# A change to a kernel

A Trainium2 kernel in raw Bass. Each change is traced through the code before it is run; then its result is given, and at the end why.

## The inputs

From the reference program:

~~~python
kernel_name = 'mk_gnn_preln_d1_gnn_r8_1869bc'
_drawn_inputs = setup_inputs
def setup_inputs(seed: int=0):
    np.random.seed(seed)
    _w = jnp.asarray
    def _rec_inputs():
        import jax
        import jax.numpy as jnp
        _gk = jax.random.key(seed)
        x = -0.0001006 + 1 * jax.random.normal(jax.random.fold_in(_gk, 1), (6250, 96), jnp.float32)
        src = jax.random.randint(jax.random.fold_in(_gk, 2), (200000,), 0, 6250, jnp.int32)
        dst = jnp.minimum((6250 * jax.random.uniform(jax.random.fold_in(_gk, 3), (200000,)) ** 2.0).astype(jnp.int32), 49999)
        _o = jnp.argsort(dst, stable=True)
        src = src[_o]
        dst = dst[_o]
        edge_attr_32 = 0.000196303 + 1.00016 * jax.random.normal(jax.random.fold_in(_gk, 11), (200000, 32), jnp.float32)
        return (x, src, dst, edge_attr_32)
    x, src, dst, edge_attr_32 = _rec_inputs()
    def _L0_gnn_setup():
        import jax, jax.numpy as jnp
        import numpy as np
        N, E = (6250, 100000)
        DIN = DOUT = 96
        DE = 32
        def _egnn_conv(x, src, dst, edge_attr, W_msg, W_edge, W_root, b):
            msg = x[src] @ W_msg + edge_attr @ W_edge
            agg = jax.ops.segment_max(msg, dst, num_segments=x.shape[0])
            agg = jnp.where(jnp.isneginf(agg), 0.0, agg)
            return agg + x @ W_root + b
        key = jax.random.key(seed)
        ks = jax.random.split(key, 10)
        rn = lambda k, sh, sc: jax.random.normal(k, sh, jnp.float32) * sc
        return {'X': rn(ks[0], (N, DIN), 1.0), 'edge_index': jax.random.randint(ks[1], (2, E), 0, N, jnp.int32), 'edge_attr': rn(ks[2], (E, DE), 1.0), 'W1_msg': rn(ks[3], (DIN, DOUT), DIN ** (-0.5)), 'W1_edge': rn(ks[4], (DE, DOUT), DE ** (-0.5)), 'W1_root': rn(ks[5], (DIN, DOUT), DIN ** (-0.5)), 'b1': jnp.zeros((DOUT,), jnp.float32), 'W2_msg': rn(ks[6], (DOUT, DOUT), DOUT ** (-0.5)), 'W2_edge': rn(ks[7], (DE, DOUT), DE ** (-0.5)), 'W2_root': rn(ks[8], (DOUT, DOUT), DOUT ** (-0.5)), 'b2': jnp.zeros((DOUT,), jnp.float32)}
    _L0_gnn_all = _L0_gnn_setup()
    _L0_gnn_in = {k: v for k, v in _L0_gnn_all.items() if k in ('W1_msg', 'W1_edge', 'W1_root', 'b1', 'W2_msg', 'W2_edge', 'W2_root', 'b2')}
    del _L0_gnn_all
    return {'x': x, 'src': src, 'dst': dst, 'edge_attr_32': edge_attr_32, 'L0_gnn_W1_msg': _L0_gnn_in['W1_msg'], 'L0_gnn_W1_edge': _L0_gnn_in['W1_edge'], 'L0_gnn_W1_root': _L0_gnn_in['W1_root'], 'L0_gnn_b1': _L0_gnn_in['b1'], 'L0_gnn_W2_msg': _L0_gnn_in['W2_msg'], 'L0_gnn_W2_edge': _L0_gnn_in['W2_edge'], 'L0_gnn_W2_root': _L0_gnn_in['W2_root'], 'L0_gnn_b2': _L0_gnn_in['b2']}
def setup_inputs(seed=0):
    import zlib
    import numpy as np
    out = dict(_drawn_inputs(seed))
    spreads = {'L0_gnn_b1': (0.0, 0.295), 'L0_gnn_b2': (0.0, 0.429)}
    factors = {}
    for name, (base, spread) in spreads.items():
        noise = np.random.default_rng([zlib.crc32(name.encode()), seed]).standard_normal(out[name].shape)
        drawn = base * np.exp(spread * noise) if base else spread * noise
        out[name] = jnp.asarray(drawn.astype(out[name].dtype))
    for name, factor in factors.items():
        out[name] = (out[name] * factor).astype(out[name].dtype)
    return out
~~~

## The kernel

This version passes the check below. Parts that the changes do not touch are left out, as marked.

~~~python
import concourse.bass as bass
from concourse import mybir
from contextlib import ExitStack
P = 128
N_NODES, N_EDGES, D, DE = 6250, 200000, 96, 32
NODE_CHUNK = 5
NODE_CHUNKS = 10
NODE_TILES = NODE_CHUNK * NODE_CHUNKS
NODE_ROWS = P * NODE_TILES
GROUP = 4
CHUNK_GROUPS = 7
CHUNK = GROUP * CHUNK_GROUPS
CHUNKS = 56
STEPS = CHUNK * CHUNKS
EDGE_ROWS = P * STEPS
ROUNDS = CHUNKS // 2
GROUPS = STEPS // GROUP
# ... lines 18 to 30 stand in the diff
    maxima_runs = maxima[0:EDGE_ROWS, :].rearrange("(p t) d -> p (t d)", p=P)
    y_runs = y_table.rearrange("(p k) d -> p (k d)", p=P)
    with ExitStack() as ctx:
        def sb(name, shape, dt=fp32):
# ... lines 35 to 54 stand in the diff
        signs = sb("signs", [P, SEARCH_COLS])
        row_f = sb("row_f", [P, SEARCH_COLS])
        row_i = sb("row_i", [P, SEARCH_COLS], i32)
        in_row = sb("in_row", [P, SEARCH_COLS])
        ends = sb("ends", [P, SEARCH_COLS])
        has_edges = sb("has_edges", [P, NODE_TILES])
        agg_row_f = sb("agg_row_f", [P, NODE_TILES])
        agg_row = sb("agg_row", [P, NODE_TILES], i32)
        agg_idx = sb("agg_idx", [P, 2, NODE_CHUNK], i32)
        agg = sb("agg", [P, 2, NODE_CHUNK * D])
# ... lines 65 to 72 stand in the diff
        w_edge_sb = sb("w_edge_sb", [P, 2, GROUP * D])
        bias_sb = sb("bias_sb", [P, 2, D])
        zero_row = sb("zero_row", [1, D])
        zero_state = sb("zero_state", [P, D])
        run_base_i = sb("run_base_i", [P, 1], i32)
        run_base = sb("run_base", [P, 1])
        dst_first = sb("dst_first", [P, 1])
        first_len = sb("first_len", [P, 1])
        goes_on = sb("goes_on", [P, 1])
        carry_cut = sb("carry_cut", [P, 1])
        one_segment = sb("one_segment", [P, 1])
        through = sb("through", [P, 1])
        through_cut = sb("through_cut", [P, D])
        through_cutT = sb("through_cutT", [D, P])
        patch_row_f = sb("patch_row_f", [P, 1])
        patch_row = sb("patch_row", [P, 1], i32)
        carryT = sb("carryT", [D, P + 1])
        patch_in = sb("patch_in", [P, D])
        patched = sb("patched", [P, D])
# ... lines 92 to 98 stand in the diff
        lastT_ps = psum[0:D, 3584:3584 + P]
        carry_ps = psum[:, 3584 + P:3584 + P + D]
        x_in = sem("x_in")
        ident_zeroed = sem("ident_zeroed")
        ident_ready = sem("ident_ready")
        blocks_zeroed = sem("blocks_zeroed")
        w_in = sem("w_in")
        zero_ready = sem("zero_ready")
        zero_stored = sem("zero_stored")
        search_in = sem("search_in")
        dst_in = sem("dst_in")
        pool_chain = sem("pool_chain")
        mids_ready = sem("mids_ready")
        signs_ready = sem("signs_ready")
        rows_found = sem("rows_found")
        rows_in = [sem(f"rows_in{b}") for b in range(SEARCH_COLS // SEARCH_BATCH)]
# ... lines 115 to 122 left out
        throughT_copied = sem("throughT_copied")
        patch_row_ready = sem("patch_row_ready")
        h_ready = sem("h_ready")
        hT_ready = sem("hT_ready")
        hT_copied = sem("hT_copied")
        node_ready = sem("node_ready")
        y_copied = sem("y_copied")
        y_stored = [sem("y_stored0"), sem("y_stored1")]
# ... lines 131 to 133 left out
        gathered = [sem(f"gathered{s}") for s in range(2 * CHUNK_GROUPS)]
        edge_ready = sem("edge_ready")
        same_ready = sem("same_ready")
        cut_ready = sem("cut_ready")
        msg_ready = sem("msg_ready")
        steps_done = sem("steps_done")
        maxima_stored = [sem("maxima_stored0"), sem("maxima_stored1")]
        lastT_ready = sem("lastT_ready")
        carryT_ready = sem("carryT_ready")
        carry_ready = sem("carry_ready")
        patch_in_ready = sem("patch_in_ready")
        patched_ready = sem("patched_ready")
# ... lines 146 to 153 stand in the diff
        def rounds(eng, layer, body):
            if layer == 0:
                body(0, 0)
                with eng.Fori(1, ROUNDS) as i:
                    body(i, i)
            else:
                with eng.Fori(0, ROUNDS) as i:
                    body(i, i + ROUNDS)
        def node_rounds(eng, stage, body):
            n = NODE_CHUNKS // 2
            if stage == 0:
                body(0, 0)
                with eng.Fori(1, n) as i:
                    body(i, i)
            else:
                with eng.Fori(0, n) as i:
                    body(i, i + n * stage)
        def past(n):
            return not (isinstance(n, int) and n < 1)
        def ring_chunk(half):
            return ring[:, half * CHUNK * D:(half + 1) * CHUNK * D]
        def ring_group(slot):
            return ring[:, slot * GROUP * D:(slot + 1) * GROUP * D]
        def ring_step(slot, j):
            at = (slot * GROUP + j) * D
            return ring[:, at:at + D]
# ... lines 180 to 186 stand in the diff
            sp.wait_ge(blocks_zeroed, 1)
            for layer in range(2):
# ... lines 189 to 200 stand in the diff
                                 .rearrange("a p c -> (a p) c")).then_inc(meta_in[half], 16)
                    if past(m):
                        sp.wait_ge(edge_ready, CHUNK_GROUPS * (2 * m + half - 1))
                    sp.dma_start(ea[:, half, :], ea_t[bass.ds(2 * i + half, 1), :, :]
# ... lines 205 to 217 stand in the diff
        def _(pool):
            links = [0]
            def link(ins):
                links[0] += 1
                ins.then_inc(pool_chain, 1)
                pool.wait_ge(pool_chain, links[0])
            link(pool.iota(node_id_i[:, :], pattern=[[1, SEARCH_COLS]], base=-1, channel_multiplier=NODE_TILES))
            link(pool.tensor_copy(node_id[:, :], node_id_i[:, :]))
# ... lines 226 to 231 stand in the diff
            pool.wait_ge(ident_zeroed, 1)
            pool.affine_select(out=ident[:, :], in_=ident[:, :], compare_op=ALU.not_equal, fill=1.0,
                               base=0, pattern=[[-1, P]], channel_multiplier=1).then_inc(ident_ready, 1)
            for b in range(SEARCH_COLS // SEARCH_BATCH):
                cols = slice(b * SEARCH_BATCH, (b + 1) * SEARCH_BATCH)
                pool.wait_ge(signs_ready, (b + 1) * SEARCH_BATCH)
                pool.tensor_scalar(row_f[:, cols], signs[:, cols], 0.5, SEARCH / 2,
                                   ALU.mult, ALU.add).then_inc(rows_found, 1)
                pool.wait_ge(rows_found, 2 * b + 1)
                pool.tensor_copy(row_i[:, cols], row_f[:, cols]).then_inc(rows_found, 1)
                pool.wait_ge(rows_found, 2 * b + 2)
                for k in range(b * SEARCH_BATCH, (b + 1) * SEARCH_BATCH):
                    pool.indirect_dma_start(
                        out=rows_sb[:, k, :], out_offset=None, in_=dst_rows[:, :],
                        in_offset=bass.IndirectOffsetOnAxis(ap=row_i[:, k:k + 1], axis=0),
                    ).then_inc(rows_in[b], 16)
            def gather_edges(layer):
                for half in range(2):
                    pool.wait_ge(y_stored[half], 16 * (NODE_CHUNKS // 2) * (layer + 1))
                def gather_round(i, m):
                    for half in range(2):
                        pool.wait_ge(meta_in[half], 16 * (m + 1))
                        if past(m):
                            pool.wait_ge(maxima_stored[half], 16 * m)
                            pool.wait_ge(steps_done, GROUP * (CHUNK_GROUPS * (2 * m + half - 1) + 1))
                        pool.nop(nofuse=True)
# ... lines 258 to 263 stand in the diff
                                    in_offset=bass.IndirectOffsetOnAxis(ap=meta_sb[:, half, t:t + 1], axis=0),
                                ).then_inc(gathered[slot], 16)
                rounds(pool, layer, gather_round)
            def patch_runs(layer):
                for half in range(2):
                    pool.wait_ge(maxima_stored[half], 16 * ROUNDS * (layer + 1))
                pool.wait_ge(patch_row_ready, 1)
                if layer:
                    pool.wait_ge(patch_stored, 16 * layer)
                pool.indirect_dma_start(
                    out=patch_in[:, :], out_offset=None, in_=maxima[:, :],
                    in_offset=bass.IndirectOffsetOnAxis(ap=patch_row[:, 0:1], axis=0),
                ).then_inc(patch_in_ready, 16)
                pool.wait_ge(patched_ready, layer + 1)
                pool.indirect_dma_start(
                    out=maxima[:, :], out_offset=bass.IndirectOffsetOnAxis(ap=patch_row[:, 0:1], axis=0),
# ... lines 280 to 282 left out
            def gather_aggregates(layer):
                pool.wait_ge(agg_rows_ready, 1)
                pool.wait_ge(zero_stored, 16)
                def agg_round(i, m):
                    n = m - NODE_CHUNKS // 2
                    for half in range(2):
                        wait_free(n, half)
                        pool.tensor_copy(agg_idx[:, half, :],
                                         agg_row[:, bass.ds((2 * i + half) * NODE_CHUNK, NODE_CHUNK)]
                                         ).then_inc(idx_ready, 1)
                        pool.wait_ge(idx_ready, 2 * n + half + 1)
                        pool.nop(nofuse=True)
                        for k in range(NODE_CHUNK):
                            pool.indirect_dma_start(
                                out=agg[:, half, k * D:(k + 1) * D], out_offset=None, in_=maxima[:, :],
                                in_offset=bass.IndirectOffsetOnAxis(ap=agg_idx[:, half, k:k + 1], axis=0),
# ... lines 299 to 305 stand in the diff
                    with pool.Fori(1, r) as i:
                        agg_round(i, i + r)
                else:
                    with pool.Fori(0, r) as i:
                        agg_round(i, i + 2 * r)
            for layer in range(2):
                gather_edges(layer)
                patch_runs(layer)
                gather_aggregates(layer)
        @block.scalar
        def _(act):
            act.wait_ge(search_in, 16)
            act.wait_ge(mids_ready, 1)
            for k in range(SEARCH_COLS):
                if k >= 2:
                    act.wait_ge(signs_ready, k - 1)
                nc.scalar.activation(junk_act[:, k % 2, :], row_last_sb[:, :], ACT.Sign, scale=-1.0,
                                     bias=node_mid[:, k:k + 1], accum_out=signs[:, k:k + 1]).then_inc(signs_ready, 1)
                if k == SEARCH_BATCH:
                    act.wait_ge(centred, 1)
                    nc.scalar.activation(squares, root_sb[:, :], ACT.Square).then_inc(squared, 1)
            act.wait_ge(var_ready, 1)
# ... lines 328 to 333 stand in the diff
                        n = 2 * m + half
# ... lines 335 to 352 stand in the diff
                rounds(act, layer, store_round)
            for layer in range(2):
                node_copies(layer)
                store_maxima(layer)
            for half in range(2):
                act.wait_ge(maxima_stored[half], 16 * ROUNDS * 2)
        @block.vector
        def _(dve):
            links = [0]
            def link(ins):
                links[0] += 1
                ins.then_inc(dve_chain, 1)
                dve.wait_ge(dve_chain, links[0])
            def tiles(ap):
                return ap.rearrange("p (k c) -> p k c", c=D)
            def per_tile(ap, n=NODE_TILES):
# ... lines 369 to 377 stand in the diff
            nc.vector.tensor_scalar(var, var, 1.0 / D, EPS, ALU.mult, ALU.add).then_inc(var_ready, 1)
# ... lines 379 to 387 stand in the diff
            link(nc.vector.tensor_scalar(one_segment[:, :], first_len[:, :], float(STEPS), None, ALU.is_equal))
            link(nc.vector.tensor_tensor(through[:, :], goes_on[:, :], one_segment[:, :], ALU.mult))
            link(nc.vector.tensor_scalar(through[:, :], through[:, :], -1.0, BIG, ALU.add, ALU.mult))
            nc.vector.tensor_copy(through_cut[:, :], through[:, 0:1].to_broadcast((P, D))).then_inc(through_ready, 1)
            link(nc.vector.scalar_tensor_tensor(patch_row_f[:, :], first_len[:, :], -1.0, run_base[:, :],
                                                ALU.add, ALU.add))
            nc.vector.tensor_copy(patch_row[:, :], patch_row_f[:, :]).then_inc(patch_row_ready, 1)
            link(nc.vector.memset(carryT[:, 0:1], 0.0))
            link(nc.vector.memset(zero_state[:, :], 0.0))
            def root_terms(stage, i, m):
                for half in range(2):
                    dve.wait_ge(node_ready, 2 * m + half + 1)
                    nc.vector.tensor_tensor(
                        tiles(root_sb[:, bass.ds((2 * i + half) * (NODE_CHUNK * D), NODE_CHUNK * D)]),
# ... lines 402 to 407 stand in the diff
                        dve.wait_ge(hT_ready, 2 * m + half - 1)
                    nc.vector.scalar_tensor_tensor(
                        tiles(h[:, half, :]),
                        tiles(root_sb[:, bass.ds((2 * i + half) * (NODE_CHUNK * D), NODE_CHUNK * D)]), 0.0,
# ... lines 412 to 417 stand in the diff
                        dve.wait_ge(rows_in[k // SEARCH_BATCH], 16 * SEARCH_BATCH)
                    ins = nc.vector.tensor_scalar(junk_dve[:, 0:SEARCH], rows_sb[:, k, :], node_id[:, k:k + 1],
                                                  0.0, ALU.is_le, ALU.add, accum_out=in_row[:, k:k + 1])
                    link(ins)
                link(nc.vector.scalar_tensor_tensor(ends[:, :], row_f[:, :], float(SEARCH), in_row[:, :],
                                                    ALU.mult, ALU.add))
                link(nc.vector.tensor_tensor(has_edges[:, :], ends[:, 1:], ends[:, 0:NODE_TILES], ALU.is_gt))
                link(nc.vector.scalar_tensor_tensor(agg_row_f[:, :], ends[:, 1:], -1.0 - EDGE_ROWS,
                                                    has_edges[:, :], ALU.add, ALU.mult))
                link(nc.vector.tensor_scalar(agg_row_f[:, :], agg_row_f[:, :], float(EDGE_ROWS), None, ALU.add))
                nc.vector.tensor_copy(agg_row[:, :], agg_row_f[:, :]).then_inc(agg_rows_ready, 1)
            def reduce_edges(layer):
                def edge_round(i, m):
                    for half in range(2):
                        dve.wait_ge(meta_in[half], 16 * (m + 1))
                        nc.vector.tensor_tensor(same[:, half, :], meta_sb[:, half, CHUNK:2 * CHUNK],
                                                meta_sb[:, half, CHUNK + 1:META], ALU.is_equal).then_inc(same_ready, 1)
                        dve.wait_ge(same_ready, 2 * m + half + 1)
                        nc.vector.tensor_scalar(cut[:, half, :], same[:, half, :], -1.0, BIG,
                                                ALU.add, ALU.mult).then_inc(cut_ready, 1)
                        dve.wait_ge(cut_ready, 2 * m + half + 1)
# ... lines 439 to 448 stand in the diff
                                prev = ring_step(0, before % (2 * CHUNK))
                                if past(GROUP * n + j):
                                    dve.wait_ge(steps_done, GROUP * n + j)
                                else:
# ... lines 453 to 459 stand in the diff
                dve.wait_ge(throughT_copied, 1)
                nc.vector.tensor_tensor_scan(carryT[:, 1:P + 1], through_cutT[:, :], lastT_ps, 0.0,
                                             ALU.add, ALU.max).then_inc(carryT_ready, 1)
                dve.wait_ge(carry_ready, layer + 1)
                dve.wait_ge(patch_in_ready, 16 * (layer + 1))
                nc.vector.scalar_tensor_tensor(patched[:, :], carry_ps, carry_cut[:, 0:1], patch_in[:, :],
                                               ALU.add, ALU.max).then_inc(patched_ready, 1)
            def update(stage):
                def update_round(i, m):
                    n = m - NODE_CHUNKS // 2
                    for half in range(2):
# ... lines 471 to 494 stand in the diff
                    with dve.Fori(1, r) as i:
                        update_round(i, i + 2 * r)
                else:
# ... lines 498 to 503 stand in the diff
            reduce_edges(1)
            carry_runs(1)
            update(2)
        @block.tensor
        def _(pe):
            pe.wait_ge(ident_ready, 1)
# ... lines 510 to 526 stand in the diff
                            pe.wait_ge(root_stored, n - 1)
                        for k in range(NODE_CHUNK):
                            for term in range(2):
                                last = nc.tensor.matmul(
                                    node_ps(half, term)[:, k * D:(k + 1) * D], hT[:, half, k * P:(k + 1) * P],
                                    w_node_sb[:, stage, term * D:(term + 1) * D], start=True, stop=True)
                        last.then_inc(node_ready, 1)
                node_rounds(pe, stage, product_round)
            def edge_products(layer):
# ... lines 536 to 550 stand in the diff
                if layer:
                    pe.wait_ge(patched_ready, layer)
                nc.tensor.transpose(lastT_ps, ring_step(2 * CHUNK_GROUPS - 1, GROUP - 1),
                                    ident[:, :]).then_inc(lastT_ready, 1)
                pe.wait_ge(carryT_ready, layer + 1)
                nc.tensor.transpose(carry_ps, carryT[:, 0:P], ident[0:D, 0:D]).then_inc(carry_ready, 1)
                pe.wait_ge(patched_ready, layer + 1)
            for layer in range(2):
                node_products(layer)
                edge_products(layer)
                carry_transposes(layer)
def kernel(**inputs):
    import numpy as np
    import concourse.bacc as bacc
    from concourse.bass_utils import run_bass_kernel_spmd
    def get(name):
        return np.asarray(inputs[name])
    x = np.zeros((NODE_ROWS, D), np.float32)
    x[:N_NODES] = get("x")
    src = np.zeros(EDGE_ROWS, np.int32)
    src[:N_EDGES] = get("src")
    dst = np.full(EDGE_ROWS, NODE_ROWS, np.int32)
    dst[:N_EDGES] = get("dst")
    ea = np.zeros((EDGE_ROWS, DE), np.float32)
    ea[:N_EDGES] = get("edge_attr_32")
    before = np.full(EDGE_ROWS, -1, np.int32)
    before.reshape(P, STEPS)[:, 1:] = dst.reshape(P, STEPS)[:, :-1]
    prev_last = np.full((P, 1), -1, np.int32)
    prev_last[1:, 0] = dst.reshape(P, STEPS)[:-1, -1]
    by_chunk = lambda a: a.reshape(P, CHUNKS, CHUNK).transpose(1, 0, 2)
# ... lines 581 to 589 stand in the diff
        "dst_rows": dst_rows,
        "row_last": dst_rows[:, -1].reshape(1, SEARCH),
        "w_node1": np.concatenate([get("L0_gnn_W1_msg"), get("L0_gnn_W1_root")], axis=1),
        "w_node2": np.concatenate([get("L0_gnn_W2_msg"), get("L0_gnn_W2_root")], axis=1),
        "w_edge1": get("L0_gnn_W1_edge"),
        "w_edge2": get("L0_gnn_W2_edge"),
        "bias1": get("L0_gnn_b1").reshape(1, D),
        "bias2": get("L0_gnn_b2").reshape(1, D),
    }
    arrays = {name: np.ascontiguousarray(a) for name, a in arrays.items()}
    nc = bacc.Bacc("TRN2", target_bir_lowering=False, num_devices=1)
# ... lines 601 to 607 stand in the diff
    return r.results[0]["out"][:N_NODES]
~~~

## The check

Each version is built for the chip and then run in the instruction-level simulator with its race detector on. The run must end, and the outputs must be finite and agree with the reference within bounds. A version can fail by a data race, a semaphore race, a deadlock, NaN or inf, wrong values, a read of memory that it has not written, or a refusal by the build. The simulator fills memory that was never written with NaN and refuses most reads of bytes that still belong to an earlier tile.

## Change 1, to the kernel above

~~~diff
--- before.py
+++ after.py
@@ -18,13 +18,15 @@
 SEARCH = 448
 SEARCH_COLS = NODE_TILES + 1
 SEARCH_BATCH = 17
+HOT = {1: 3, 3: 3, 5: 3}
+HOTS = len(HOT)
 META = 2 * CHUNK + 1
 assert SEARCH * SEARCH == EDGE_ROWS and SEARCH_COLS % SEARCH_BATCH == 0
 BIG = 3.4e38
 EPS = 1e-5
 SLOPE = 0.01
-def build(nc, x, meta, ea_t, dst_runs, prev_last, dst_rows, row_last, w_nodes, w_edges, biases, out):
-    fp32, i32 = mybir.dt.float32, mybir.dt.int32
+def build(nc, x, meta, hot_src, ea_t, dst_runs, prev_last, dst_rows, row_last, w_nodes, w_edges, biases, out):
+    fp32, bf16, i32 = mybir.dt.float32, mybir.dt.bfloat16, mybir.dt.int32
     ALU, ACT, AX = mybir.AluOpType, mybir.ActivationFunctionType, mybir.AxisListType
     y_table = nc.dram_tensor("y_table", (NODE_ROWS, D), fp32, kind="Internal").ap()
     maxima = nc.dram_tensor("maxima", (EDGE_ROWS + 1, D), fp32, kind="Internal").ap()
@@ -35,20 +37,32 @@
             return ctx.enter_context(nc.sbuf_tensor(name, shape, dt))
         def sem(name):
             return ctx.enter_context(nc.semaphore(name))
-        x_sb = sb("x_sb", [P, NODE_TILES * D])
         root_sb = sb("root_sb", [P, NODE_TILES * D])
         ring = sb("ring", [P, 2 * CHUNK * D])
-        squares = ring[:, 0:NODE_TILES * D]
+        x_sb = ring[:, 0:NODE_TILES * D]
+        squares = x_sb
         ea = sb("ea", [P, 2, CHUNK_GROUPS * P])
         meta_sb = sb("meta_sb", [P, 2, META], i32)
         same = sb("same", [P, 2, CHUNK])
         cut = sb("cut", [P, 2, CHUNK])
-        dst_sb = sb("dst_sb", [P, STEPS], i32)
+        y_parts = sb("y_parts", [P, 3, NODE_TILES * D], bf16)
+        dst_sb = y_parts[:, 0, 0:2 * STEPS].bitcast(i32)
+        dst_junk = y_parts[:, 1, 0:STEPS]
         prev_sb = sb("prev_sb", [P, 1], i32)
-        rows_sb = sb("rows_sb", [P, SEARCH_COLS, SEARCH], i32)
+        search_space = sb("search_space", [P, SEARCH_COLS * SEARCH], i32)
+        rows_sb = search_space[:, :].rearrange("p (k c) -> p k c", c=SEARCH)
+        wide = search_space[:, 0:(HOTS + 1) * NODE_TILES * P // 2].bitcast(bf16).rearrange(
+            "p (q k e) -> p q k e", k=NODE_TILES, e=P)
+        tile_no = wide[:, HOTS, :, :]
+        tile_row_i = sb("tile_row_i", [P, NODE_TILES], i32)
+        tile_row = sb("tile_row", [P, NODE_TILES], bf16)
+        hot_sb = sb("hot_sb", [P, 2, HOTS * P], i32)
+        hot_tile = sb("hot_tile", [P, 2, HOTS * P], bf16)
+        minus_base = sb("minus_base", [P, 1])
+        rest = sb("rest", [P, 2, NODE_CHUNK * D])
         row_last_sb = sb("row_last_sb", [P, SEARCH], i32)
         junk_act = sb("junk_act", [P, 2, SEARCH], mybir.dt.bfloat16)
-        junk_dve = sb("junk_dve", [P, STEPS], mybir.dt.bfloat16)
+        junk_dve = sb("junk_dve", [P, SEARCH], bf16)
         node_id_i = sb("node_id_i", [P, SEARCH_COLS], i32)
         node_id = sb("node_id", [P, SEARCH_COLS])
         node_mid = sb("node_mid", [P, SEARCH_COLS])
@@ -65,8 +79,8 @@
         h = sb("h", [P, 2, NODE_CHUNK * D])
         hT = sb("hT", [D, 2, NODE_CHUNK * P])
         y_sb = sb("y_sb", [P, 2, NODE_CHUNK * D])
-        pre = sb("pre", [P, 2, NODE_CHUNK * D])
-        res = sb("res", [P, 2, NODE_CHUNK * D])
+        x_again = rest
+        res = y_sb
         stats = sb("stats", [P, 4, NODE_TILES])
         ident = sb("ident", [P, P])
         w_node_sb = sb("w_node_sb", [D, 2, 2 * D])
@@ -92,7 +106,8 @@
         psum = ctx.enter_context(nc.psum_tensor("psum", [P, 8 * 512], fp32))
         def edge_bank(g):
             return psum[:, 512 * g:512 * g + GROUP * D]
-        hT_ps = psum[0:D, 0:NODE_CHUNK * P]
+        def hT_ps(half):
+            return psum[0:D, 3072 * half:3072 * half + NODE_CHUNK * P]
         def node_ps(half, term):
             bank = 2 + 2 * half + term
             return psum[:, 512 * bank:512 * bank + NODE_CHUNK * D]
@@ -146,8 +161,16 @@
         patch_stored = sem("patch_stored")
         idx_ready = sem("idx_ready")
         agg_in = [sem("agg_in0"), sem("agg_in1")]
-        pre_ready = sem("pre_ready")
-        act_ready = sem("act_ready")
+        updated = sem("updated")
+        x_again_in = [sem("x_again_in0"), sem("x_again_in1")]
+        hot_in = [sem("hot_in0"), sem("hot_in1")]
+        hot_tile_ready = sem("hot_tile_ready")
+        onehot_ready = sem("onehot_ready")
+        y_hi_ready = sem("y_hi_ready")
+        rest_ready = sem("rest_ready")
+        y_mid_ready = sem("y_mid_ready")
+        y_parts_ready = sem("y_parts_ready")
+        sum_ready = sem("sum_ready")
         res_ready = sem("res_ready")
         out_stored = [sem("out_stored0"), sem("out_stored1")]
         block = ctx.enter_context(nc.Block())
@@ -180,7 +203,7 @@
         @block.sync
         def _(sp):
             sp.dma_start(row_last_sb[:, :], row_last.to_broadcast((P, SEARCH))).then_inc(search_in, 16)
-            sp.dma_start(x_sb[:, :], x.rearrange("(p k) d -> p (k d)", p=P)).then_inc(x_in, 16)
+            sp.dma_start(x_sb, x.rearrange("(p k) d -> p (k d)", p=P)).then_inc(x_in, 16)
             for layer in range(2):
                 sp.dma_start(w_node_sb[:, layer, :], w_nodes[layer]).then_inc(w_in, 16)
                 sp.dma_start(bias_sb[:, layer, :], biases[layer].to_broadcast((P, D))).then_inc(w_in, 16)
@@ -189,12 +212,19 @@
                 for j in range(GROUP):
                     sp.dma_start(w_edge_sb[j * DE:(j + 1) * DE, layer, j * D:(j + 1) * D],
                                  w_edges[layer]).then_inc(w_in, 16)
-            sp.dma_start(dst_sb[:, :], dst_runs).then_inc(dst_in, 16)
+            sp.dma_start(dst_sb, dst_runs).then_inc(dst_in, 16)
             sp.dma_start(prev_sb[:, :], prev_last).then_inc(dst_in, 16)
             sp.wait_ge(zero_ready, 1)
             sp.dma_start(maxima[EDGE_ROWS:EDGE_ROWS + 1, :], zero_row[:, :]).then_inc(zero_stored, 16)
+            def load_hot(c, half):
+                sp.dma_start(hot_sb[:, half, :], hot_src[c, :, :].rearrange("a b c -> (a b) c")
+                             .to_broadcast((P, HOTS * P))).then_inc(hot_in[half], 16)
+            load_hot(slice(0, 1), 0)
             def load_round(i, m):
                 for half in range(2):
+                    if past(m):
+                        sp.wait_ge(hot_tile_ready, 2 * m + half)
+                    load_hot(bass.ds(2 * i + half + 1, 1), 1 - half)
                     if past(m):
                         sp.wait_ge(steps_done, GROUP * CHUNK_GROUPS * (2 * m + half - 1))
                     sp.dma_start(meta_sb[:, half, :], meta[bass.ds(2 * i + half, 1), :, :]
@@ -205,13 +235,23 @@
                                  .rearrange("a p c -> (a p) c")).then_inc(ea_in[half], 16)
             rounds(sp, 0, load_round)
             rounds(sp, 1, load_round)
+            x_runs = x.rearrange("(p k) d -> p (k d)", p=P)
             out_runs = out.rearrange("(p k) d -> p (k d)", p=P)
+            sp.wait_ge(y_parts_ready, 2 * NODE_CHUNKS)
             def store_round(i, m):
+                for half in range(2):
+                    if past(i):
+                        sp.wait_ge(res_ready, 2 * i + half - 1)
+                    sp.dma_start(x_again[:, half, :],
+                                 x_runs[:, bass.ds((2 * i + half) * (NODE_CHUNK * D), NODE_CHUNK * D)]
+                                 ).then_inc(x_again_in[half], 16)
                 for half in range(2):
                     sp.wait_ge(res_ready, 2 * i + half + 1)
                     sp.dma_start(out_runs[:, bass.ds((2 * i + half) * (NODE_CHUNK * D), NODE_CHUNK * D)],
                                  res[:, half, :]).then_inc(out_stored[half], 16)
-            node_rounds(sp, 2, store_round)
+            store_round(0, 0)
+            with sp.Fori(1, NODE_CHUNKS // 2) as i:
+                store_round(i, i)
             for half in range(2):
                 sp.wait_ge(out_stored[half], 16 * (NODE_CHUNKS // 2))
         @block.gpsimd
@@ -226,6 +266,9 @@
             pool.tensor_scalar(node_mid[:, :], node_id[:, :], 0.5, None, ALU.add).then_inc(mids_ready, 1)
             link(pool.iota(run_base_i[:, :], pattern=[[0, 1]], base=0, channel_multiplier=STEPS))
             pool.tensor_copy(run_base[:, :], run_base_i[:, :]).then_inc(mids_ready, 1)
+            pool.tensor_scalar(minus_base[:, :], node_id[:, 0:1], 1.0, -1.0, ALU.add, ALU.mult).then_inc(mids_ready, 1)
+            link(pool.iota(tile_row_i[:, :], pattern=[[1, NODE_TILES]], base=0, channel_multiplier=0))
+            pool.tensor_copy(tile_row[:, :], tile_row_i[:, :]).then_inc(mids_ready, 1)
             pool.memset(w_edge_sb[:, :, :], 0.0).then_inc(blocks_zeroed, 1)
             pool.memset(zero_row[:, :], 0.0).then_inc(zero_ready, 1)
             pool.memset(ident[:, :], 0.0).then_inc(ident_zeroed, 1)
@@ -258,6 +301,8 @@
                         for g in range(CHUNK_GROUPS):
                             slot = half * CHUNK_GROUPS + g
                             for j in range(GROUP):
+                                if HOT.get(g) == j:
+                                    continue
                                 t = g * GROUP + j
                                 pool.indirect_dma_start(
                                     out=ring_step(slot, j), out_offset=None, in_=y_table[:, :],
@@ -299,7 +344,7 @@
                             ).then_inc(agg_in[half], 16)
                 def wait_free(n, half):
                     if past(n):
-                        pool.wait_ge(pre_ready, 2 * n + half - 1)
+                        pool.wait_ge(updated, 2 * n + half - 1)
                 r = NODE_CHUNKS // 2
                 if layer == 0:
                     agg_round(0, r)
@@ -328,6 +373,12 @@
             nc.scalar.activation(stats[:, 2, :], stats[:, 1, :], ACT.Sqrt).then_inc(std_ready, 1)
             act.wait_ge(throughT_ready, 1)
             nc.scalar.copy(through_cutT[:, :], lastT_ps).then_inc(throughT_copied, 1)
+            act.wait_ge(mids_ready, 3)
+            def place_hot(half):
+                nc.scalar.activation(hot_tile[:, half, :], hot_sb[:, half, :], ACT.Identity,
+                                     bias=minus_base[:, 0:1]).then_inc(hot_tile_ready, 1)
+            act.wait_ge(hot_in[0], 16)
+            place_hot(0)
             def node_copies(stage):
                 def copy_round(i, m):
                     for half in range(2):
@@ -335,18 +386,26 @@
                         act.wait_ge(hT_ready, n + 1)
                         if past(m):
                             act.wait_ge(node_ready, n - 1)
-                        nc.scalar.copy(hT[:, half, :], hT_ps).then_inc(hT_copied, 1)
+                        nc.scalar.copy(hT[:, half, :], hT_ps(half)).then_inc(hT_copied, 1)
+                    for half in range(2):
+                        n = 2 * m + half
+                        cols = bass.ds((2 * i + half) * (NODE_CHUNK * D), NODE_CHUNK * D)
                         act.wait_ge(node_ready, n + 1)
                         if past(m):
                             act.wait_ge(y_stored[half], 16 * m)
+                            act.wait_ge(rest_ready, n - 1)
                         nc.scalar.copy(y_sb[:, half, :], node_ps(half, 0)).then_inc(y_copied, 1)
                         act.wait_ge(y_copied, n + 1)
-                        act.dma_start(y_runs[:, bass.ds((2 * i + half) * (NODE_CHUNK * D), NODE_CHUNK * D)],
-                                      y_sb[:, half, :]).then_inc(y_stored[half], 16)
+                        act.dma_start(y_runs[:, cols], y_sb[:, half, :]).then_inc(y_stored[half], 16)
+                        nc.scalar.copy(y_parts[:, 0, cols], y_sb[:, half, :]).then_inc(y_hi_ready, 1)
                 node_rounds(act, stage, copy_round)
             def store_maxima(layer):
                 def store_round(i, m):
                     for half in range(2):
+                        act.wait_ge(hot_in[1 - half], 16 * (m + 1 + half))
+                        if past(2 * m + half):
+                            act.wait_ge(onehot_ready, HOTS * (2 * m + half))
+                        place_hot(1 - half)
                         act.wait_ge(steps_done, CHUNK * (2 * m + half + 1))
                         act.dma_start(maxima_runs[:, bass.ds((2 * i + half) * (CHUNK * D), CHUNK * D)],
                                       ring_chunk(half)).then_inc(maxima_stored[half], 16)
@@ -369,9 +428,9 @@
                 return ap.unsqueeze(2).to_broadcast((P, n, D))
             mean, var, std, rstd = (stats[:, s, :] for s in range(4))
             dve.wait_ge(x_in, 16)
-            link(nc.vector.tensor_reduce(mean, tiles(x_sb[:, :]), axis=AX.X, op=ALU.add))
+            link(nc.vector.tensor_reduce(mean, tiles(x_sb), axis=AX.X, op=ALU.add))
             link(nc.vector.tensor_scalar(mean, mean, 1.0 / D, None, ALU.mult))
-            nc.vector.tensor_tensor(tiles(root_sb[:, :]), tiles(x_sb[:, :]), per_tile(mean),
+            nc.vector.tensor_tensor(tiles(root_sb[:, :]), tiles(x_sb), per_tile(mean),
                                     ALU.subtract).then_inc(centred, 1)
             dve.wait_ge(squared, 1)
             link(nc.vector.tensor_reduce(var, tiles(squares), axis=AX.X, op=ALU.add))
@@ -379,9 +438,9 @@
             dve.wait_ge(std_ready, 1)
             link(nc.vector.reciprocal(rstd, std))
             dve.wait_ge(dst_in, 32)
-            dve.wait_ge(mids_ready, 2)
+            dve.wait_ge(mids_ready, 4)
             link(nc.vector.tensor_copy(dst_first[:, :], dst_sb[:, 0:1]))
-            link(nc.vector.tensor_scalar(junk_dve[:, :], dst_sb[:, :], dst_first[:, 0:1], 0.0, ALU.is_equal,
+            link(nc.vector.tensor_scalar(dst_junk, dst_sb, dst_first[:, 0:1], 0.0, ALU.is_equal,
                                          ALU.add, accum_out=first_len[:, :]))
             link(nc.vector.tensor_tensor(goes_on[:, :], prev_sb[:, :], dst_first[:, :], ALU.is_equal))
             link(nc.vector.tensor_scalar(carry_cut[:, :], goes_on[:, :], -1.0, BIG, ALU.add, ALU.mult))
@@ -402,6 +461,18 @@
                         tiles(node_ps(half, 1)),
                         bias_sb[:, stage, :].unsqueeze(1).to_broadcast((P, NODE_CHUNK, D)),
                         ALU.add).then_inc(root_stored, 1)
+            def split_y(i, m):
+                for half in range(2):
+                    n = 2 * m + half
+                    cols = bass.ds((2 * i + half) * (NODE_CHUNK * D), NODE_CHUNK * D)
+                    dve.wait_ge(y_hi_ready, n + 1)
+                    nc.vector.tensor_tensor(rest[:, half, :], y_sb[:, half, :], y_parts[:, 0, cols],
+                                            ALU.subtract).then_inc(rest_ready, 1)
+                    dve.wait_ge(rest_ready, n + 1)
+                    nc.vector.tensor_copy(y_parts[:, 1, cols], rest[:, half, :]).then_inc(y_mid_ready, 1)
+                    dve.wait_ge(y_mid_ready, n + 1)
+                    nc.vector.tensor_tensor(y_parts[:, 2, cols], rest[:, half, :], y_parts[:, 1, cols],
+                                            ALU.subtract).then_inc(y_parts_ready, 1)
             def norm_round(i, m):
                 for half in range(2):
                     if past(m):
@@ -412,6 +483,13 @@
                         per_tile(stats[:, 3, bass.ds((2 * i + half) * NODE_CHUNK, NODE_CHUNK)], NODE_CHUNK),
                         ALU.max, ALU.mult).then_inc(h_ready, 1)
                 root_terms(0, i, m)
+                split_y(i, m)
+            def build_onehot(q, half, built):
+                dve.wait_ge(hot_tile_ready, built)
+                nc.vector.tensor_tensor(
+                    wide[:, q, :, :],
+                    hot_tile[:, half, q * P:(q + 1) * P].unsqueeze(1).to_broadcast((P, NODE_TILES, P)),
+                    tile_no, ALU.is_equal).then_inc(onehot_ready, 1)
             def find_ends():
                 for k in range(SEARCH_COLS):
                     if k % SEARCH_BATCH == 0:
@@ -439,10 +517,11 @@
                         for g in range(CHUNK_GROUPS):
                             slot = half * CHUNK_GROUPS + g
                             n = CHUNK_GROUPS * (2 * m + half) + g
-                            dve.wait_ge(gathered[slot], 16 * GROUP * (m + 1))
+                            dve.wait_ge(gathered[slot], 16 * (GROUP - (g in HOT)) * (m + 1))
                             dve.wait_ge(edge_ready, n + 1)
-                            nc.vector.tensor_tensor(ring_group(slot), ring_group(slot), edge_bank(g),
-                                                    ALU.add).then_inc(msg_ready, 1)
+                            own = GROUP * D if g not in HOT else HOT[g] * D
+                            nc.vector.tensor_tensor(ring_group(slot)[:, 0:own], ring_group(slot)[:, 0:own],
+                                                    edge_bank(g)[:, 0:own], ALU.add).then_inc(msg_ready, 1)
                             dve.wait_ge(msg_ready, n + 1)
                             for j in range(GROUP):
                                 before = slot * GROUP + j - 1
@@ -453,7 +532,10 @@
                                     prev = zero_state[:, :]
                                 nc.vector.scalar_tensor_tensor(
                                     ring_step(slot, j), prev, cut[:, half, g * GROUP + j:g * GROUP + j + 1],
-                                    ring_step(slot, j), ALU.add, ALU.max).then_inc(steps_done, 1)
+                                    edge_bank(g)[:, j * D:(j + 1) * D] if HOT.get(g) == j else ring_step(slot, j),
+                                    ALU.add, ALU.max).then_inc(steps_done, 1)
+                            if g in HOT:
+                                build_onehot(list(HOT).index(g), 1 - half, 2 * m + half + 2)
                 rounds(dve, layer, edge_round)
             def carry_runs(layer):
                 dve.wait_ge(lastT_ready, layer + 1)
@@ -471,24 +553,24 @@
                         cols = bass.ds((2 * i + half) * (NODE_CHUNK * D), NODE_CHUNK * D)
                         c = 2 * n + half
                         dve.wait_ge(agg_in[half], 16 * NODE_CHUNK * (n + 1))
-                        nc.vector.tensor_tensor(pre[:, half, :], agg[:, half, :], root_sb[:, cols],
-                                                ALU.add).then_inc(pre_ready, 1)
-                        dve.wait_ge(pre_ready, c + 1)
+                        nc.vector.tensor_tensor(agg[:, half, :], agg[:, half, :], root_sb[:, cols],
+                                                ALU.add).then_inc(sum_ready, 1)
+                        dve.wait_ge(sum_ready, c + 1)
                         if stage == 1:
                             dve.wait_ge(hT_ready, 2 * m + half - 1)
                         nc.vector.scalar_tensor_tensor(
-                            h[:, half, :], pre[:, half, :], SLOPE, pre[:, half, :],
-                            ALU.mult, ALU.max).then_inc(h_ready if stage == 1 else act_ready, 1)
+                            h[:, half, :], agg[:, half, :], SLOPE, agg[:, half, :],
+                            ALU.mult, ALU.max).then_inc(updated, 1)
                         if stage == 2:
-                            dve.wait_ge(act_ready, 2 * i + half + 1)
-                            free_res(i, half)
-                            nc.vector.tensor_tensor(res[:, half, :], h[:, half, :], x_sb[:, cols],
+                            dve.wait_ge(updated, c + 1)
+                            dve.wait_ge(x_again_in[half], 16 * (i + 1))
+                            if past(i):
+                                dve.wait_ge(out_stored[half], 16 * i)
+                            nc.vector.tensor_tensor(res[:, half, :], h[:, half, :], x_again[:, half, :],
                                                     ALU.add).then_inc(res_ready, 1)
                     if stage == 1:
                         root_terms(1, i, m)
-                def free_res(i, half):
-                    if past(i):
-                        dve.wait_ge(out_stored[half], 16 * i)
+                        split_y(i, m)
                 r = NODE_CHUNKS // 2
                 if stage == 2:
                     update_round(0, 2 * r)
@@ -498,6 +580,9 @@
                     node_rounds(dve, stage, update_round)
             node_rounds(dve, 0, norm_round)
             find_ends()
+            link(nc.vector.tensor_copy(tile_no, tile_row[:, :].unsqueeze(2).to_broadcast((P, NODE_TILES, P))))
+            for q in range(HOTS):
+                build_onehot(q, 0, 1)
             reduce_edges(0)
             carry_runs(0)
             update(1)
@@ -510,17 +595,23 @@
             pe.wait_ge(w_in, 16 * (4 + 2 * GROUP))
             pe.wait_ge(through_ready, 1)
             nc.tensor.transpose(lastT_ps, through_cut[:, :], ident[:, :]).then_inc(throughT_ready, 1)
+            pe.wait_ge(throughT_copied, 1)
             def node_products(stage):
                 def product_round(i, m):
                     for half in range(2):
                         n = 2 * m + half
-                        pe.wait_ge(h_ready, n + 1)
-                        if past(n):
-                            pe.wait_ge(hT_copied, n)
+                        if stage == 0:
+                            pe.wait_ge(h_ready, n + 1)
+                        else:
+                            pe.wait_ge(updated, n - NODE_CHUNKS + 1)
+                        if past(m):
+                            pe.wait_ge(hT_copied, n - 1)
                         for k in range(NODE_CHUNK):
-                            last = nc.tensor.transpose(hT_ps[:, k * P:(k + 1) * P],
+                            last = nc.tensor.transpose(hT_ps(half)[:, k * P:(k + 1) * P],
                                                        h[:, half, k * D:(k + 1) * D], ident[:, :])
                         last.then_inc(hT_ready, 1)
+                    for half in range(2):
+                        n = 2 * m + half
                         pe.wait_ge(hT_copied, n + 1)
                         if past(m):
                             pe.wait_ge(y_copied, n - 1)
@@ -536,15 +627,26 @@
                 for_nodes = NODE_CHUNKS * (layer + 1)
                 pe.wait_ge(y_copied, for_nodes)
                 pe.wait_ge(root_stored, for_nodes)
+                pe.wait_ge(y_parts_ready, for_nodes)
                 def edge_round(i, m):
                     for half in range(2):
                         pe.wait_ge(ea_in[half], 16 * (m + 1))
                         for g in range(CHUNK_GROUPS):
                             n = CHUNK_GROUPS * (2 * m + half) + g
                             if past(n - CHUNK_GROUPS + 1):
-                                pe.wait_ge(msg_ready, n - CHUNK_GROUPS + 1)
-                            nc.tensor.matmul(edge_bank(g), ea[:, half, g * P:(g + 1) * P],
-                                             w_edge_sb[:, layer, :], start=True, stop=True).then_inc(edge_ready, 1)
+                                pe.wait_ge(steps_done, GROUP * (n - CHUNK_GROUPS + 1))
+                            last = nc.tensor.matmul(edge_bank(g), ea[:, half, g * P:(g + 1) * P],
+                                                    w_edge_sb[:, layer, :], start=True, stop=g not in HOT)
+                            if g in HOT:
+                                j, q = HOT[g], list(HOT).index(g)
+                                pe.wait_ge(onehot_ready, HOTS * (2 * m + half) + q + 1)
+                                for k in range(NODE_TILES):
+                                    for part in range(3):
+                                        last = nc.tensor.matmul(
+                                            edge_bank(g)[:, j * D:(j + 1) * D], wide[:, q, k, :],
+                                            y_parts[:, part, k * D:(k + 1) * D],
+                                            start=False, stop=(k, part) == (NODE_TILES - 1, 2))
+                            last.then_inc(edge_ready, 1)
                 rounds(pe, layer, edge_round)
             def carry_transposes(layer):
                 pe.wait_ge(steps_done, STEPS * (layer + 1))
@@ -581,9 +683,13 @@
     meta = np.concatenate([by_chunk(src), by_chunk(before)[:, :, :1], by_chunk(dst)], axis=2)
     ea_t = ea.reshape(P, CHUNKS, CHUNK_GROUPS, GROUP, DE).transpose(1, 3, 4, 2, 0)
     dst_rows = dst.reshape(SEARCH, SEARCH)
+    hot_steps = [GROUP * g + j for g, j in HOT.items()]
+    hot_src = src.reshape(P, CHUNKS, CHUNK)[:, :, hot_steps].transpose(1, 2, 0).reshape(CHUNKS, 1, HOTS * P)
+    hot_src = np.concatenate([hot_src, hot_src[:1]])
     arrays = {
         "x_rows": x,
         "meta": meta,
+        "hot_src": hot_src,
         "ea_t": ea_t.reshape(CHUNKS, GROUP * DE, CHUNK_GROUPS * P),
         "dst_runs": dst.reshape(P, STEPS),
         "prev_last": prev_last,
@@ -601,7 +707,7 @@
     ap = {name: nc.dram_tensor(name, a.shape, mybir.dt.from_np(a.dtype), kind="ExternalInput").ap()
           for name, a in arrays.items()}
     out = nc.dram_tensor("out", (NODE_ROWS, D), mybir.dt.float32, kind="ExternalOutput").ap()
-    build(nc, ap["x_rows"], ap["meta"], ap["ea_t"], ap["dst_runs"], ap["prev_last"], ap["dst_rows"],
+    build(nc, ap["x_rows"], ap["meta"], ap["hot_src"], ap["ea_t"], ap["dst_runs"], ap["prev_last"], ap["dst_rows"],
           ap["row_last"], [ap["w_node1"], ap["w_node2"]], [ap["w_edge1"], ap["w_edge2"]],
           [ap["bias1"], ap["bias2"]], out)
     r = run_bass_kernel_spmd(nc, [arrays], core_ids=[0])
~~~

### Trace

Step 1. Hunks in order.
- Constants: HOT, HOTS; build gains `hot_src`, `bf16`.
- SBUF: x_sb and squares become ring columns 0:4800; y_parts (bf16) also holds dst_sb and dst_junk; search_space holds rows_sb and wide/tile_no; hot_sb, hot_tile, minus_base and rest are new; pre goes; res becomes y_sb, x_again becomes rest.
- PSUM: hT_ps(half) at column 0 or 3072.
- Semaphores: pre_ready, act_ready out; updated, hot_in, hot_tile_ready, onehot_ready, rest_ready and others in.
- SP: hot loads, x_again loads.
- Pool: minus_base, tile_row, hot steps skipped, wait_free on updated.
- ACT: place_hot, copies in two half loops, y_parts part 0.
- DVE: split_y, build_onehot, the scan reads PSUM at hot steps, agg updated in place.
- PE: transposes for both halves first, bf16 one-hot products.
- Host: hot_src with one extra chunk.

Step 2. Space. Large per-partition bytes: root 19200, ring 21504, ea 7168, y_parts 28800, search_space 91392, hot_sb 3072, hot_tile 1536, rest 3840. The remaining tensors bring the sum to about 211000 against about 208 KiB. Growth is 37552 added minus 35392 removed, about 2160. `wide` needs 4*50*128*2 = 51200 of the 91392. It fits, narrowly.

Step 3. Ring alias. DVE reads x_sb up to `centred`; Square waits `centred` before overwriting it. Gathers into ring wait y_stored, which lies behind h and so behind var. The order holds.

Step 4. y_parts alias. ACT writes part 0 after node_ready, which needs h_ready, issued by DVE after its linked reads of dst_sb. dst_junk is likewise linked before split_y. Closed.

Step 5. PSUM. hT_ps(0) covers 0..639 (banks 0, 1); hT_ps(1) covers 3072..3711 (banks 6, 7), overlapping lastT_ps at 3584..3711. Does the first transpose destroy data that ACT still reads? `pe.wait_ge(throughT_copied, 1)` closes it. node_ps uses banks 2 to 5. Edge bank 6 comes after y_copied of all chunks, and hence after the hT copies. Layer 1's rounds return to bank 7 only after patched_ready.

Step 6. Node rounds. Round 0: h0 and h1, two transposes, two hT copies, products, root terms, split. At m=1, half 0, ACT waits rest_ready >= 1, and DVE raised that in round 0. No cycle appears. rest[half] is rewritten two chunks later, with later DVE operations already waited on in between; the Trainium skill's VectorE page says the next operation starts only when the pipe is empty.

Step 7. Hot chain, steady state. For chunk c = 2m+half, ACT places chunk c+1 in slot 1-half. At m=0, half 0 it waits hot_in[1] >= 16; half 1 waits hot_in[0] >= 32. At m=1, half 0, SP waits hot_tile_ready >= 2, so chunk 1 has left hot_sb[1] before chunk 3 lands there. The last build needs 2*55+1+2 = 113 placements, and 1+112 occur. hot_src has 57 rows, and the greatest index is 2*27+1+1 = 56. These counts agree.

Step 8. Hot chain, peeled round. What orders the second load of hot_sb[0]? The call before the rounds is `load_hot(slice(0, 1), 0)`, which writes hot_sb[0]. `rounds(sp, 0, load_round)` then runs body(0, 0) with the Python integer m=0. Half 0 executes `load_hot(bass.ds(2 * i + half + 1, 1), 1 - half)`: chunk 1 into hot_sb[1], fresh. Half 1 executes the same line: chunk 2 into slot 1-1 = 0, hot_sb[0] again. Its guard is `if past(m): sp.wait_ge(hot_tile_ready, 2 * m + half)`, and past(0) is False, so the needed wait for 1 is never emitted. The steps_done and edge_ready waits between them are behind the same false test. SP therefore issues chunk 0, chunk 1, meta, ea and chunk 2 with no wait.

Step 9. Does anything else order them? Both loads are DMAs from SP. The skill's DMA page says two DMAs through the same engine are not ordered and that the completion semaphore is the only order available. SP never waits on hot_in. The two writes of hot_sb[0] are unordered. ACT's `place_hot(0)` reads that buffer after only `act.wait_ge(hot_in[0], 16)`, and comes after 51 Sign activations, so chunk 2 may land before or during the read. The same wait can also be met by a mix of both loads' increments, a secondary semaphore fault. If chunk 2 wins, chunk 0's one-hot tiles select the wrong nodes.

Step 10. Remaining places. hot_tile = src - 50p in bf16: values 0..49 are exact, larger ones round but never into that range. The one-hot product contracts over p with y_parts of tile k, the right row. The fp32 product opens the bank with start and the bf16 ones accumulate in columns j*96. PE now waits steps_done before reusing a bank, which covers the scan's PSUM read; that scan has one PSUM tensor input. hot_tile is overwritten only after onehot_ready >= 3c, after chunk c-1's builds.

Step 11. Update. agg[half] is refilled after `updated` >= 2n+half-1; n=1, half 0 needs 1, the first h. PE waits updated n-9, so 1..10. x_again loads wait y_parts_ready 20, then res_ready. res in y_sb follows y_stored through the layer-2 gathers. All hold.

Step 12. Weighing. The missing wait in round 0, half 1 is present on every schedule: two in-flight DMA writes to hot_sb[0], plus ACT's read. The write overlap comes before ACT reaches its ambiguous wait, and wrong values would appear later still. The forecast is a data race on hot_sb[0], with a semaphore race on hot_in[0] as the nearest alternative.

Verdict before the run: it fails with a data race (chance of passing: 4 in 100).

### Result

The version failed with a data race.

~~~text
RaceCondition: Single-core race (core 0)
WRITE(hot_sb) without proper synchronization with prior op WRITE(hot_sb) that updates hot_in0 to 16, but this WRITE only waited on hot_in0 >= 0. Both are SDMA packets (numbered per (queue, engine) ring, over the whole run, in the order their producers registered them): prior is packets on HWDGE queue of SP (qSPDynamicHW) engines 0,1,2,3,4,5,6,7,8,9,10,11,12,13,14,15 (#17 on engine 0); current is packets on HWDGE queue of SP (qSPDynamicHW) engines 0,1,2,3,4,5,6,7,8,9,10,11,12,13,14,15 (#21 on engine 0): same ring (engine 0), but no packet from #17 up to (not including) #21 carries DMB or WB, an [cut]
Prior Instruction I-71 :  SP DMACopy out=[dt.int32@hot_sb_set:[[768, 128], [1, 384]]] in=[dt.int32@hot_src_set:[[0, 128], [1, 384]]] queue=qSPDynamicHW mode=Copy oob_is_err=True cce_op=AluOpType.bypass single_packet=False ant_dge_precooked=True  update:S[hot_in0]+=16
Current Instruction I-75 :  SP DMACopy out=[dt.int32@hot_sb_set:[[768, 128], [1, 384]]] in=[dt.int32@hot_src_set+768:[[0, 128], [1, 384]]] queue=qSPDynamicHW mode=Copy oob_is_err=True cce_op=AluOpType.bypass single_packet=False ant_dge_precooked=True  update:S[hot_in0]+=16
~~~

## Trying a fix

Step 8 found it: I-71 is chunk 0's load into `hot_sb[0]`, and I-75, at source offset 768 = 2 * 384, is chunk 2's. `past(m)` drops the wait, hence `hot_in0 >= 0`. The repair tests the count itself, so that half 1 waits for 1.

~~~diff
--- before.py
+++ after.py
@@ -223,5 +223,5 @@
             def load_round(i, m):
                 for half in range(2):
-                    if past(m):
+                    if past(2 * m + half):
                         sp.wait_ge(hot_tile_ready, 2 * m + half)
                     load_hot(bass.ds(2 * i + half + 1, 1), 1 - half)
~~~

Chunk 2 now loads only after `place_hot(0)`, which itself follows `hot_in[0]` reaching 16, so write, read and semaphore are all ordered. No deadlock appears: the first placement needs only loads SP has already issued, and later guards are unchanged. No space is added. The early stop leaves the accumulating one-hot products and the space shared by `ring` and `y_parts` untested; their recounted waits hold, so passing is likely. Chance of passing: 83 in 100.

The patched version passed the check.

The run confirms the forecast: the data race is gone and no second fault shows in the simulator; the patched version was not run on a chip. The patch cures the fault, since the second write of `hot_sb[0]` now waits for the read of the first. It gives up the overlap of that load with the first placement, and SP issues the loads of `meta_sb` and `ea` for half 1 of round 0 only after the same wait.

## Why change 1 failed

The rule is on the Trainium skill's DMA page: sharing a queue and an engine does not order two DMAs, and the order a kernel has is a wait on the first one's completion. Here that wait reaches SP through ACT's placement. Before the change `hot_sb` did not exist, and with no load ahead of the rounds `past(m)` suited both halves of `meta_sb`.

A chip can be harmed too: no wait keeps chunk 2 from overwriting chunk 0's indices before ACT reads them, giving a wrong one-hot. Not run.

The trace in hindsight. The forecast was right. Step 8 decided it, by evaluating the guard in the peeled round, and step 9 gave the ordering rule.

Step 6 is false in "the next operation starts only when the pipe is empty": the VectorE page adds that an operation that is not held starts earlier. What protects `rest` is that `split_y` waits on `rest_ready` and `y_mid_ready` of the following chunk first.

The counts hold: 37552 - 35392 = 2160 bytes of growth, 113 placements, greatest index 56, and `updated` from 1 to 10.

The second fault named, the ambiguous wait on `hot_in[0]`, is absent from the patched version, since the second load follows the wait it could confuse.

To carry over. When a prefetch before a loop fills one half of a double buffer and the first round is peeled, evaluate the buffer-free guard for each half of that round: a guard on the round number alone misses the half that the prefetch already used.
